# Final residual stage: earlier buffer release for the loads, in-place last add, and first-trip stores taken straight from the preloaded tiles

A Trainium2 kernel in raw Bass, reviewed for correctness before it was run.

## The reference

~~~python
import numpy as np
import jax
import jax.numpy as jnp
def _softmax(x, axis=-1):
    return jax.nn.softmax(x, axis=axis)
def _gelu(x):
    return jax.nn.gelu(x, approximate=True)
def _silu(x):
    return jax.nn.silu(x)
def _sigmoid(x):
    return jax.nn.sigmoid(x)
def _layernorm(x, axis=-1, eps=1e-05):
    m = jnp.mean(x, axis=axis, keepdims=True)
    v = jnp.var(x, axis=axis, keepdims=True)
    return (x - m) / jnp.sqrt(v + eps)
def _scatter_add(tgt, idx, src, axis=0):
    return tgt.at[idx].add(src)
def _segment_sum(src, seg, n):
    return jax.ops.segment_sum(src, seg, n)
kernel_name = 'mk_recurrent_d1_jaxref_r4_57ef6a'
def setup_inputs(seed: int=0):
    np.random.seed(seed)
    _w = jnp.asarray
    def _L0_attn_setup():
        import jax, jax.numpy as jnp
        import numpy as np
        import math
        NUM_HEADS = 8
        EMB = 256
        HEAD_DIM = 128
        B, T = (1, 1024)
        def sinusoidal_pe(T, d, dtype=jnp.float32):
            pos = jnp.arange(T, dtype=dtype)[:, None]
            inv_freq = jnp.exp(-math.log(10000.0) * jnp.arange(0, d, 2, dtype=dtype) / d)
            ang = pos * inv_freq[None, :]
            pe = jnp.zeros((T, d), dtype=dtype)
            pe = pe.at[:, 0::2].set(jnp.sin(ang))
            pe = pe.at[:, 1::2].set(jnp.cos(ang))
            return pe
        key = jax.random.key(seed)
        ks = jax.random.split(key, 6)
        s = lambda fan_in: 1.0 / math.sqrt(fan_in)
        x = jax.random.normal(ks[0], (B, T, EMB), dtype=jnp.float32)
        Wq = jax.random.normal(ks[1], (EMB, NUM_HEADS * HEAD_DIM), dtype=jnp.float32) * s(EMB)
        bq = jax.random.normal(ks[2], (NUM_HEADS * HEAD_DIM,), dtype=jnp.float32) * s(EMB)
        Wkv = jax.random.normal(ks[3], (EMB, 2 * HEAD_DIM), dtype=jnp.float32) * s(EMB)
        bkv = jax.random.normal(ks[4], (2 * HEAD_DIM,), dtype=jnp.float32) * s(EMB)
        Wo = jax.random.normal(ks[5], (NUM_HEADS * HEAD_DIM, EMB), dtype=jnp.float32) * s(NUM_HEADS * HEAD_DIM)
        return {'x': x, 'Wq': Wq, 'bq': bq, 'Wkv': Wkv, 'bkv': bkv, 'Wo': Wo}
    _L0_attn_in = _L0_attn_setup()
    def _L0_ffn_setup():
        import jax, jax.numpy as jnp
        import numpy as np
        NEG_INF = -1e+30
        def _moe_forward(x, router_w, router_b, w1, b1, w2, b2, top_k=2):
            B, S, D = x.shape
            E = router_w.shape[1]
            logits = jnp.einsum('bsd,de->bse', x, router_w) + router_b
            top_vals, top_idx = jax.lax.top_k(logits, top_k)
            keep = jax.nn.one_hot(top_idx, E, dtype=logits.dtype).sum(-2) > 0
            sparse_logits = jnp.where(keep, logits, NEG_INF)
            gating = jax.nn.softmax(sparse_logits, axis=-1)
            xf = x.reshape(-1, D)
            gf = gating.reshape(-1, E)
            h = jax.nn.relu(jnp.einsum('td,edh->eth', xf, w1) + b1[:, None, :])
            y = jnp.einsum('eth,ehd->etd', h, w2) + b2[:, None, :]
            out = jnp.einsum('etd,te->td', y, gf)
            return out.reshape(B, S, D)
        key = jax.random.key(seed)
        ks = jax.random.split(key, 5)
        B, S, D, E, H = (2, 512, 256, 8, 1024)
        scale = 0.02
        return {'x': jax.random.normal(ks[0], (B, S, D), dtype=jnp.float32), 'router_w': jax.random.normal(ks[1], (D, E), dtype=jnp.float32) * scale, 'router_b': jnp.zeros((E,), dtype=jnp.float32), 'w1': jax.random.normal(ks[2], (E, D, H), dtype=jnp.float32) * scale, 'b1': jnp.zeros((E, H), dtype=jnp.float32), 'w2': jax.random.normal(ks[3], (E, H, D), dtype=jnp.float32) * scale, 'b2': jnp.zeros((E, D), dtype=jnp.float32)}
    _L0_ffn_in = _L0_ffn_setup()
    _d = {'L0_attn_x': _L0_attn_in['x'], 'L0_attn_Wq': _L0_attn_in['Wq'], 'L0_attn_bq': _L0_attn_in['bq'], 'L0_attn_Wkv': _L0_attn_in['Wkv'], 'L0_attn_bkv': _L0_attn_in['bkv'], 'L0_attn_Wo': _L0_attn_in['Wo'], 'L0_ffn_router_w': _L0_ffn_in['router_w'], 'L0_ffn_router_b': _L0_ffn_in['router_b'], 'L0_ffn_w1': _L0_ffn_in['w1'], 'L0_ffn_b1': _L0_ffn_in['b1'], 'L0_ffn_w2': _L0_ffn_in['w2'], 'L0_ffn_b2': _L0_ffn_in['b2']}
    _x0 = _d['L0_attn_x']
    _d['L0_attn_x'] = jax.random.normal(jax.random.fold_in(jax.random.key(seed), 1), (4, 1024, 256), dtype=_x0.dtype)
    del _x0
    return _d
def reference(L0_attn_x, L0_attn_Wq, L0_attn_bq, L0_attn_Wkv, L0_attn_bkv, L0_attn_Wo, L0_ffn_router_w, L0_ffn_router_b, L0_ffn_w1, L0_ffn_b1, L0_ffn_w2, L0_ffn_b2):
    def _L0_attn_ref(x, Wq, bq, Wkv, bkv, Wo):
        import jax, jax.numpy as jnp
        import numpy as np
        import math
        NUM_HEADS = 8
        EMB = 256
        HEAD_DIM = 128
        B, T = (1, 1024)
        def sinusoidal_pe(T, d, dtype=jnp.float32):
            pos = jnp.arange(T, dtype=dtype)[:, None]
            inv_freq = jnp.exp(-math.log(10000.0) * jnp.arange(0, d, 2, dtype=dtype) / d)
            ang = pos * inv_freq[None, :]
            pe = jnp.zeros((T, d), dtype=dtype)
            pe = pe.at[:, 0::2].set(jnp.sin(ang))
            pe = pe.at[:, 1::2].set(jnp.cos(ang))
            return pe
        Bsz, Tlen, E = x.shape
        q = (x @ Wq + bq).reshape(Bsz, Tlen, NUM_HEADS, HEAD_DIM)
        kv = x @ Wkv + bkv
        k, v = (kv[..., :HEAD_DIM], kv[..., HEAD_DIM:])
        q = jnp.transpose(q, (0, 2, 1, 3))
        pe = sinusoidal_pe(Tlen, HEAD_DIM, x.dtype)
        q = q + pe[None, None, :, :]
        k = k + pe[None, :, :]
        scale = 1.0 / math.sqrt(HEAD_DIM)
        scores = jnp.einsum('bhqd,bkd->bhqk', q, k) * scale
        causal = jnp.tril(jnp.ones((Tlen, Tlen), dtype=bool))
        scores = jnp.where(causal[None, None, :, :], scores, jnp.finfo(scores.dtype).min)
        probs = jax.nn.softmax(scores, axis=-1)
        attn = jnp.einsum('bhqk,bkd->bhqd', probs, v)
        out = jnp.transpose(attn, (0, 2, 1, 3)).reshape(Bsz, Tlen, NUM_HEADS * HEAD_DIM)
        return out @ Wo
    def _L0_ffn_ref(x, router_w, router_b, w1, b1, w2, b2):
        import jax, jax.numpy as jnp
        import numpy as np
        NEG_INF = -1e+30
        def _moe_forward(x, router_w, router_b, w1, b1, w2, b2, top_k=2):
            B, S, D = x.shape
            E = router_w.shape[1]
            logits = jnp.einsum('bsd,de->bse', x, router_w) + router_b
            top_vals, top_idx = jax.lax.top_k(logits, top_k)
            keep = jax.nn.one_hot(top_idx, E, dtype=logits.dtype).sum(-2) > 0
            sparse_logits = jnp.where(keep, logits, NEG_INF)
            gating = jax.nn.softmax(sparse_logits, axis=-1)
            xf = x.reshape(-1, D)
            gf = gating.reshape(-1, E)
            h = jax.nn.relu(jnp.einsum('td,edh->eth', xf, w1) + b1[:, None, :])
            y = jnp.einsum('eth,ehd->etd', h, w2) + b2[:, None, :]
            out = jnp.einsum('etd,te->td', y, gf)
            return out.reshape(B, S, D)
        return _moe_forward(x, router_w, router_b, w1, b1, w2, b2, top_k=2)
    x = L0_attn_x
    xn = _layernorm(x, axis=-1)
    s = _L0_attn_ref(xn, L0_attn_Wq, L0_attn_bq, L0_attn_Wkv, L0_attn_bkv, L0_attn_Wo)
    g = _silu(_L0_ffn_ref(xn, L0_ffn_router_w, L0_ffn_router_b, L0_ffn_w1, L0_ffn_b1, L0_ffn_w2, L0_ffn_b2))
    x = x + s * g
    return x
_drawn_inputs = setup_inputs
def setup_inputs(seed=0):
    import zlib
    import numpy as np
    out = dict(_drawn_inputs(seed))
    spreads = {'L0_ffn_router_b': (0.0, 0.8), 'L0_ffn_b1': (0.0, 0.8), 'L0_ffn_b2': (0.0, 0.8)}
    factors = {'L0_attn_Wq': 5.256,
     'L0_attn_bq': 8.0,
     'L0_attn_Wkv': 3.946,
     'L0_attn_bkv': 8.0,
     'L0_attn_Wo': 3.833,
     'L0_ffn_router_w': 4.453,
     'L0_ffn_w1': 5.74,
     'L0_ffn_w2': 4.607}
    for name, (base, spread) in spreads.items():
        noise = np.random.default_rng([zlib.crc32(name.encode()), seed]).standard_normal(out[name].shape)
        drawn = base * np.exp(spread * noise) if base else spread * noise
        out[name] = jnp.asarray(drawn.astype(out[name].dtype))
    for name, factor in factors.items():
        out[name] = (out[name] * factor).astype(out[name].dtype)
    return out
~~~

## The kernel before

This version passed the check below.

Parts that the change does not touch are left out, as marked.

~~~python
from contextlib import ExitStack
import numpy as np
import concourse.bass as bass
from concourse import mybir
F32, F16, BF16, I32, U32 = (mybir.dt.float32, mybir.dt.float16, mybir.dt.bfloat16, mybir.dt.int32,
                            mybir.dt.uint32)
ALU, ACT, AX = mybir.AluOpType, mybir.ActivationFunctionType, mybir.AxisListType
ds = bass.ds
P = 128
WS = 64.0
EPS = 1e-5
MASKED = -3.0e38
FAR = -3.0e38
HEADS, HD = 8, 128
BLK = 256
PASSES = ((0, 0), (0, 1), (1, 0))
C_ID, C_MASK, C_UP, C_E = 0, P, 2 * P, 3 * P
def constants(tokens, experts, seq):
    most = tokens // BLK
    blocks = 2 * tokens // BLK + experts - 1
    q, k = np.arange(P)[:, None], np.arange(P)[None, :]
    c = np.concatenate([
# ... lines 23 to 44 left out
def build(nc, x, wq, bq, wkv, bkv, wo, rw, rb, w1, b1, w2, b2, cst, pe, out):
    NB_, T, D = x.shape
    N = NB_ * T
    NT = N // P
    E, _, H = w1.shape
    DC, HT = D // P, H // P
    QT = T // P
    MOST = N // BLK
    NBLK = 2 * N // BLK + E - 1
    FREE = NBLK * BLK // P - 2 * NT
    C_TH, C_BL, C_FR = C_E + E, C_E + E + MOST, C_E + E + MOST + NBLK
    CW = C_FR + FREE
    SC = float(HD) ** -0.25
    ROW = D + 2
    SLOTS = NBLK * BLK
    EARLY = 4
# ... lines 61 to 64 left out
    xp_d = nc.dram_tensor("xn_split", (N, 2 * D), F16, kind="Internal").ap()
    s_d = nc.dram_tensor("attention", (N, D), F32, kind="Internal").ap()
    rows_d = nc.dram_tensor("expert_rows", (SLOTS, ROW), I32, kind="Internal").ap()
    acc_d = nc.dram_tensor("mixture", (N + BLK, D), F32, kind="Internal").ap()
# ... lines 69 to 72 left out
    xT_d = nc.dram_tensor("xn_transposed", (P, 2 * DC, N), F16, kind="Internal").ap()
    def tensors(ctx):
        def pb(name, shape, dt):
            return ctx.enter_context(nc.psum_tensor(name, shape, dt))
        def sem(name):
            return ctx.enter_context(nc.semaphore(name))
# ... lines 79 to 86 left out
    B_Q, B_K = E * HT, E * HT + HEADS
# ... lines 88 to 104 left out
    R = 3
# ... lines 106 to 111 left out
    ld = [whole.enter_context(nc.semaphore(f"ld{i}")) for i in range(R)]
    lt = [whole.enter_context(nc.semaphore(f"lt{i}")) for i in range(R)]
    od_ = [whole.enter_context(nc.semaphore(f"o_dma{j}")) for j in range(4)]
    with ExitStack() as ctx:
# ... lines 116 to 136 left out
        L = sb("L", [P, NT, E], F32)
# ... lines 138 to 189 left out
        def _(eng):
            for dst, src in ((c_sb[:, :], cst), (rw_s[:, :, :], rw.rearrange("(c p) e -> p c e", p=P)),
# ... lines 192 to 194 left out
                             (brow[E * HT + HEADS:, :], bkv.rearrange("(h p) -> h p", p=P))):
                eng.dma_start(dst, src).then_inc(s_c, 16)
            for dst, src in ((wst[:, :].rearrange("p (c n) -> p c n", c=DC), wq.rearrange("(c p) n -> p c n", p=P)),
                             (kvst[:, :, :], wkv.rearrange("(c p) n -> p c n", p=P)),
                             (wst2[:, :].rearrange("p (h n) -> p h n", h=HEADS), wo.rearrange("(h p) n -> p h n", p=P)),
                             (bv[:, :], bkv[HD:2 * HD].partition_broadcast(P)),
                             (pe_sb[:, :], pe)):
                eng.dma_start(dst, src).then_inc(s_w, 16)
            eng.wait_ge(s_z, 1)
            def std(k, sl):
# ... lines 205 to 208 left out
            eng.activation(rw_p[:, 0], rw_s[:, :, :], ACT.Copy, scale=WS).then_inc(s_wh, 1)
            for dst, src in ((id32, C_ID), (id16, C_ID), (idb, C_ID), (maskb, C_MASK), (up16, C_UP)):
                eng.activation(dst[:, :], c_sb[:, src:src + P], ACT.Copy).then_inc(s_cc, 1)
            def his(g):
                sl = slice(g * G4, (g + 1) * G4)
# ... lines 214 to 241 left out
        def _(eng):
# ... lines 243 to 255 left out
            def logits(g):
                eng.wait_ge(s_te, g * 2 + 2)
                eng.wait_ge(s_td, g * 2 + 2)
                src, at = (xTb, 0) if g == 0 else (xT, (g - 1) * T)
                for t in range(G4):
                    k = 0
                    for a, b in PASSES:
                        for c in range(DC):
                            mm = eng.matmul(psL[:, (g * G4 + t) * E:(g * G4 + t + 1) * E],
                                            src[:, 2 * a + c, at + t * P:at + (t + 1) * P],
                                            rw_p[:, b, c, :], start=(k == 0), stop=(k == 3 * DC - 1))
                            k += 1
# ... lines 268 to 279 left out
        def _(eng):
# ... lines 281 to 291 left out
            def variance(g, sl):
                eng.wait_ge(s_bn, g * G4)
                step(eng.tensor_tensor(mv[:, sl, 0], st[:, sl, 1], st[:, sl, 4], ALU.add))
                step(eng.tensor_tensor(rs[:, 1, sl], st[:, sl, 1], st[:, sl, 4], ALU.subtract))
                link(eng.tensor_tensor(rs[:, 2, sl], st[:, sl, 2], st[:, sl, 5], ALU.add))
                step(eng.tensor_scalar(mv[:, sl, 0], mv[:, sl, 0], 0.5, None, ALU.mult))
                link(eng.tensor_tensor(rs[:, 1, sl], rs[:, 1, sl], rs[:, 1, sl], ALU.mult))
                link(eng.tensor_scalar(rs[:, 1, sl], rs[:, 1, sl], 0.25, None, ALU.mult))
                eng.scalar_tensor_tensor(mv[:, sl, 1], rs[:, 2, sl], 1.0 / D, rs[:, 1, sl], ALU.mult, ALU.add).then_inc(s_var, 1)
            def rstd(k, sl):
                eng.wait_ge(s_sd, k)
                step(eng.tensor_scalar(rs[:, 1, sl], mv[:, sl, 1], EPS, None, ALU.add))
                link(eng.reciprocal(rs[:, 2, sl], rs[:, 0, sl]))
                link(eng.tensor_tensor(rs[:, 3, sl], rs[:, 2, sl], rs[:, 2, sl], ALU.mult))
                link(eng.tensor_tensor(rs[:, 3, sl], rs[:, 3, sl], rs[:, 1, sl], ALU.mult))
                link(eng.tensor_scalar(rs[:, 3, sl], rs[:, 3, sl], -0.5, 1.5, ALU.mult, ALU.add))
                link(eng.tensor_tensor(rs[:, 0, sl], rs[:, 2, sl], rs[:, 3, sl], ALU.mult))
            def normalise(g):
# ... lines 310 to 332 left out
            eng.wait_ge(s_wh, 4)
            for dst, src, hi in ((wkv_p[:, 1], kvst[:, :, :], wkv_p[:, 0]),
                                 (wq_p[:, 2048:], wst[:, :], wq_p[:, 0:2048]),
                                 (wo_p[:, 1], wst2[:, :].rearrange("p (h n) -> p h n", h=HEADS), wo_p[:, 0])):
                eng.scalar_tensor_tensor(dst, src, WS, hi, ALU.mult, ALU.subtract).then_inc(s_wl, 1)
            out_of_psum(2)
            out_of_psum(3)
# ... lines 340 to 344 left out
            link(eng.scalar_tensor_tensor(L[:, :, :], psL[:, :].rearrange("p (n e) -> p n e", e=E), 1.0 / WS,
                                          rbb[:, :].unsqueeze(1).to_broadcast([P, NT, E]), ALU.mult, ALU.add))
            src = L
            for i in range(2):
                link(eng.tensor_reduce(m_[i][:, :], src[:, :, :], AX.X, ALU.max))
                link(eng.tensor_tensor(cand[:, :, :], src[:, :, :], wide(m_[i][:, :]), ALU.is_lt))
                link(eng.scalar_tensor_tensor(cand[:, :, :], cand[:, :, :], float(E), ids, ALU.mult, ALU.add))
                link(eng.tensor_reduce(ix[i][:, :], cand[:, :, :], AX.X, ALU.min))
                link(eng.tensor_tensor(oh[i][:, :, :], ids, wide(ix[i][:, :]), ALU.is_equal))
                if i == 0:
                    link(eng.scalar_tensor_tensor(L2[:, :, :], oh[0][:, :, :], FAR, L[:, :, :], ALU.mult, ALU.add))
                    src = L2
            eng.tensor_tensor(M16[:, :].rearrange("p (n e) -> p n e", e=E), oh[0][:, :, :], oh[1][:, :, :],
                              ALU.add).then_inc(s_pick, 1)
            eng.tensor_tensor(ex[:, 2, :], m_[1][:, :], m_[0][:, :], ALU.subtract).then_inc(s_diff, 1)
            eng.wait_ge(s_e, 1)
            link(eng.tensor_scalar(ex[:, 1, :], ex[:, 0, :], 1.0, None, ALU.add))
            link(eng.reciprocal(gate[:, 0, :], ex[:, 1, :]))
            step(eng.tensor_tensor(gate[:, 1, :], ex[:, 0, :], gate[:, 0, :], ALU.mult))
# ... lines 364 to 367 left out
            while by < NT:
                a, b = sc[cur], sc[1 - cur]
                step(eng.tensor_copy(b[:, 0:by, :], a[:, 0:by, :]))
                link(eng.tensor_tensor(b[:, by:, :], a[:, by:, :], a[:, 0:NT - by, :], ALU.add))
                cur, by = 1 - cur, 2 * by
            cnt = sc[cur][:, NT - 1, :]
            cm = cmpb[:, 0:MOST * E].rearrange("p (e k) -> p e k", e=E)
            step(eng.tensor_copy(nbl[:, 1, :], cnt))
            link(eng.tensor_tensor(cm, c_sb[:, C_TH:C_TH + MOST].unsqueeze(1).to_broadcast([P, E, MOST]),
                                   cnt.unsqueeze(2).to_broadcast([P, E, MOST]), ALU.is_lt))
            link(eng.tensor_reduce(nbl[:, 0, :], cm, AX.X, ALU.add))
            link(eng.tensor_copy(se[0][:, :, :], nbl[:, :, :]))
            ce, by = 0, 1
            while by < E:
                a, b = se[ce], se[1 - ce]
                step(eng.tensor_copy(b[:, :, 0:by], a[:, :, 0:by]))
                link(eng.tensor_tensor(b[:, :, by:], a[:, :, by:], a[:, :, 0:E - by], ALU.add))
                ce, by = 1 - ce, 2 * by
            ends = se[ce][:, 0, :]
# ... lines 387 to 389 left out
            link(eng.tensor_tensor(rank[:, :, :], sc[cur][:, :, :], tot[:, :, :], ALU.subtract))
            link(eng.tensor_tensor(rank[:, :, :], rank[:, :, :], psR[:, 0, :].rearrange("p (n e) -> p n e", e=E), ALU.add))
            link(eng.scalar_tensor_tensor(rank[:, :, :], first[:, 0, :].unsqueeze(1).to_broadcast([P, NT, E]), float(BLK),
                                          rank[:, :, :], ALU.mult, ALU.add))
            for i in range(2):
                link(eng.tensor_tensor(cand[:, :, :], oh[i][:, :, :], rank[:, :, :], ALU.mult))
                link(eng.tensor_reduce(ix[i][:, :], cand[:, :, :], AX.X, ALU.add))
                step(eng.tensor_copy(pos[:, i, :], ix[i][:, :]))
            cb = cmpb[:, 0:NBLK * E].rearrange("p (k e) -> p k e", e=E)
            link(eng.tensor_tensor(cb, c_sb[:, C_BL:C_BL + NBLK].unsqueeze(2).to_broadcast([P, NBLK, E]),
                                   ends.unsqueeze(1).to_broadcast([P, NBLK, E]), ALU.is_ge))
            link(eng.tensor_reduce(bf[:, :], cb, AX.X, ALU.add))
            step(eng.tensor_scalar(blk_e[:, :], bf[:, :], float(E - 1), None, ALU.min))
            link(eng.scalar_tensor_tensor(fre[:, :], first[:, 0, :], float(BLK), first[:, 1, :], ALU.mult, ALU.subtract))
# ... lines 404 to 407 left out
            link(eng.tensor_tensor(cf, cf, nbl[:, 1, :].unsqueeze(1).to_broadcast([P, FREE, E]), ALU.mult))
            link(eng.tensor_reduce(frs[:, :], cf, AX.X, ALU.add))
            step(eng.tensor_tensor(free[:, :], frs[:, :], jj, ALU.add))
    with whole:
        attention(nc, locals())
        experts(nc, locals())
def attention(nc, v):
    NB_, T, QT, N, D, DC, E, H = (v[k] for k in ("NB_", "T", "QT", "N", "D", "DC", "E", "H"))
# ... lines 416 to 421 left out
    PRIME = 16
    ORDER = (0, 4, 1, 5, 2, 6, 3, 7)
    CHUNKS = [1 if u < 4 else 2 for u in ORDER]
    CUM = [sum(CHUNKS[:p]) for p in range(9)]
    CH = CUM[8]
    AHEAD_S = (2, 4)
    AHEAD_E = 1
    AHEAD_R = 0
    WC = E * W1 // NT
    LATE = E - EARLY
    PAIRS = sorted(range(QT // 2), key=lambda g: max(ORDER.index(2 * g), ORDER.index(2 * g + 1)))
    ENDS = [max(ORDER.index(2 * g), ORDER.index(2 * g + 1)) for g in PAIRS]
    V = len(PAIRS)
    assert WC == 512 and T == 2 * WC and EARLY * W2 == NT * D
    with ExitStack() as ctx:
        pb, sem = v["tensors"](ctx)
        low = Arena(nc, v["attn_at"])
        sb = low.take
# ... lines 440 to 461 left out
        AGO = [2, 4, 2, 4]
# ... lines 463 to 465 left out
        names = ("a_sc", "a_max", "a_exp", "a_rec", "a_nrm", "a_tr", "a_hi", "a_lo", "a_pv", "a_ah", "a_al",
                 "j_mm", "j_t", "j_hi", "j_lo", "o_mm", "o_cp", "a_pr", "a_waited")
        (sc_, mx_, ex_, rc_, nm_, tr_, hi_, lo_, pv_, ah_, al_, jm_, jt_, jh_, jl_, om_, oc_, primed, waited) = map(sem, names)
        od_ = v["od_"]
        xl_, z_, zi_, fr_, za_ = map(sem, ("x_next", "zero_rows", "zero_ids", "free_rows", "zero_acc"))
        w_l, w_h, w_c, w_u = sem("w_ld"), sem("w_hi"), sem("w_scaled"), sem("w_used")
        l_l = [sem(f"late_ld{i}") for i in range(2)]
        l_h, l_o = sem("late_hi"), sem("late_lo")
        r_l = [sem(f"r_ld{i}") for i in range(2)]
        r_c, r_s = sem("r_copy"), sem("r_scatter")
        JOBS = 4 + 2 * HEADS
        block = ctx.enter_context(nc.Block())
        qoff = HEADS * T
        def prime(eng, sems):
            for s in sems:
                eng.sem_inc(s, PRIME)
            eng.sem_inc(primed, 1)
        def at(h, p):
            return h + p // 8, p % 8
        def piece(n, part):
            return ((w1_p[:, ds(n * WC + part * E * W1, WC)], wst[:, 0:WC]),
                    (w2_p[:, ds(n * (2 * D) + part * D, D)], wst[:, WC:]))
        def ahead(p):
            return [p + a for par, a in enumerate(AHEAD_S) if (p + a) % 2 == par]
        NTH = [p + (1 - 2 * (p % 2)) * (AHEAD_S[1] - AHEAD_S[0] == 2) for p in range(8)]
        AT_FIRST = sorted((p for p in range(max(AHEAD_S)) if p < AHEAD_S[p % 2]), key=lambda p: NTH[p])
        @block.tensor
        def _(eng):
            prime(eng, (sc_, tr_, pv_))
            eng.wait_ge(primed, 4)
            def proj(out, lhs, rhs):
# ... lines 497 to 501 left out
                return mm
            with eng.Fori(0, NB_) as b:
                eng.wait_ge(xl_, b * 16)
                for j in range(2):
# ... lines 506 to 508 left out
                for j in range(2):
# ... lines 510 to 514 left out
                    mm.then_inc(jm_, 1)
                with eng.Fori(0, HEADS // 2) as hh:
                    for j in range(4):
                        eng.wait_ge(jt_, b * JOBS + hh * 4 + (j + 1))
                        proj(bank[j], lambda a, c: wq_p[:, ds(hh * 2 * HD + ((2 * a + c) * HEADS * HD + (j // 2) * HD), HD)],
                             lambda a, c: xTb[:, 2 * a + c, (j % 2) * 512:(j % 2 + 1) * 512]).then_inc(jm_, 1)
                def scores(h, p):
# ... lines 522 to 524 left out
                    for lo in range(0, n, 512):
# ... lines 526 to 528 left out
                        for k, (a, c) in enumerate(PASSES):
                            mm = eng.matmul(o, qp[:, ds(h * T + (a * qoff + u * P), P)], kp[:, c, lo:lo + w],
                                            start=(k == 0), stop=(k == 2 and not last))
                        if last:
# ... lines 533 to 583 left out
                head(0, True, False)
                with eng.Fori(1, HEADS - 1) as h:
                    head(h, False, False)
                head(HEADS - 1, False, True)
# ... lines 588 to 600 left out
        def _(eng):
            prime(eng, (ex_, hi_, ah_, oc_))
            eng.wait_ge(primed, 4)
            with eng.Fori(0, NB_) as b:
                def job(kind, j, jj, h):
                    eng.wait_ge(jt_, b * JOBS + jj)
# ... lines 607 to 612 left out
                    else:
                        eng.activation(qp[:, ds(h * T + (j % 2) * 512, 512)], tmp[:, j, :], ACT.Identity,
                                       bias=bias[:, ds(h + B_Q, 1)]).then_inc(jh_, 1)
                for j in range(4):
                    if j % 2 == 0:
                        eng.wait_ge(od_[j], b * 16)
                    job("kkvv"[j], j, j + 1, None)
                with eng.Fori(0, HEADS // 2) as hh:
                    for j in range(4):
                        job("q", j, hh * 4 + (4 + j + 1), hh * 2 + j // 2)
# ... lines 623 to 636 left out
                def outs(h, n):
                    eng.wait_ge(pv_, b * 8 * V + h * V + (n + 1 + PRIME))
                    eng.activation(qp[:, ds(h * T + PAIRS[n] * 2 * P, 2 * P)], psO[:, 0:2 * P], ACT.Copy).then_inc(ah_, 1)
                def head(h, first, last):
                    for p in range(8):
# ... lines 642 to 649 left out
                        if p == 4:
                            n = b * HEADS + h
                            eng.wait_ge(w_l, n * 32 + 32)
                            for dst, src in piece(n, 0):
                                a = eng.activation(dst, src, ACT.Copy, scale=WS)
                            a.then_inc(w_h, 1)
                for p in range(AHEAD_E):
                    expo(0, p)
                head(0, True, False)
                with eng.Fori(1, HEADS - 1) as h:
                    head(h, False, False)
                head(HEADS - 1, False, True)
# ... lines 662 to 669 left out
        def _(eng):
            prime(eng, (mx_, rc_, lo_, al_))
            eng.wait_ge(primed, 4)
            with eng.Fori(0, NB_) as b:
                def unscale(kind, j, jj, lojj):
                    eng.wait_ge(jm_, b * JOBS + jj)
                    eng.wait_ge(jl_, b * JOBS + lojj)
                    if kind == "v":
                        eng.scalar_tensor_tensor(tmp[:, j, :].rearrange("p (t n) -> p t n", n=P),
                                                 bank[j].rearrange("p (t n) -> p t n", n=P), 1.0 / WS,
                                                 bv[:, :].unsqueeze(1).to_broadcast([P, 4, P]), ALU.mult, ALU.add).then_inc(jt_, 1)
                    else:
                        eng.scalar_tensor_tensor(tmp[:, j, :], bank[j], SC / WS, pe_sb[:, (j % 2) * 512:(j % 2 + 1) * 512],
                                                 ALU.mult, ALU.add).then_inc(jt_, 1)
                def rest(kind, j, jj, h):
                    eng.wait_ge(jh_, b * JOBS + jj)
# ... lines 686 to 691 left out
                    elif kind == "k":
                        eng.scalar_tensor_tensor(kp[:, 1, j * 512:(j + 1) * 512], tmp[:, j, :], bias[:, B_K:B_K + 1],
                                                 kp[:, 0, j * 512:(j + 1) * 512], ALU.add, ALU.subtract).then_inc(jl_, 1)
                    else:
                        eng.scalar_tensor_tensor(qp[:, ds(h * T + (qoff + (j % 2) * 512), 512)], tmp[:, j, :],
                                                 bias[:, ds(h + B_Q, 1)], qp[:, ds(h * T + (j % 2) * 512, 512)],
                                                 ALU.add, ALU.subtract).then_inc(jl_, 1)
                for j in range(4):
                    unscale("kkvv"[j], j, j + 1, 0)
# ... lines 701 to 709 left out
                q_jobs(0, True)
                with eng.Fori(1, HEADS // 2) as hh:
                    q_jobs(hh, False)
                rest("q", 3, JOBS, HEADS - 1)
# ... lines 714 to 730 left out
                def outs(h, n):
                    eng.wait_ge(ah_, b * 8 * V + h * V + (n + 1 + PRIME))
                    at_ = PAIRS[n] * 2 * P
                    eng.tensor_tensor(qp[:, ds(h * T + (qoff + at_), 2 * P)], psO[:, 0:2 * P], qp[:, ds(h * T + at_, 2 * P)],
                                      ALU.subtract).then_inc(al_, 1)
                def head(h, first, last):
# ... lines 737 to 752 left out
                head(0, True, False)
                with eng.Fori(1, HEADS - 1) as h:
                    head(h, False, False)
                head(HEADS - 1, False, True)
# ... lines 757 to 760 left out
            for n in range(LATE):
                e = EARLY + n
                eng.wait_ge(l_l[n % 2], 16 * (n // 2 + 1))
                w = w2_p[:, 2 * e * W2:2 * (e + 1) * W2].rearrange("p (m a w) -> p a m w", a=2, w=D)
                src = w2st[n % 2].rearrange("p (m w) -> p m w", w=D)
                eng.tensor_scalar(w[:, 0], src, WS, None, ALU.mult).then_inc(l_h, 1)
                eng.wait_ge(l_h, n + 1)
                eng.scalar_tensor_tensor(w[:, 1], src, WS, w[:, 0], ALU.mult, ALU.subtract).then_inc(l_o, 1)
        @block.gpsimd
        def _(eng):
            def wait(sem, value):
                eng.wait_ge(sem, value)
                eng.sem_inc(waited, 1)
            prime(eng, (nm_,))
            eng.memset(zrow[:, :, :], 0).then_inc(z_, 1)
# ... lines 776 to 784 left out
            wait(za_, 16)
            with eng.Fori(0, NB_) as b:
                with eng.Fori(0, HEADS) as h:
                    n = b * HEADS + h
                    for p in range(8):
# ... lines 790 to 793 left out
                        if p == 0:
                            wait(r_s, n * 32)
                            for s in range(2):
                                eng.tensor_copy(rowb[s][:, D:D + 1], tok[:, ds(n, 1)]).then_inc(r_c, 1)
                                eng.tensor_copy(rowb[s][:, D + 1:D + 2].bitcast(F32), gate[:, s, ds(n, 1)]).then_inc(r_c, 1)
                                eng.tensor_copy(idx[s][:, :], pos[:, s, ds(n, 1)]).then_inc(r_c, 1)
                        if p in (2, 4):
                            s = p // 2 - 1
# ... lines 802 to 808 left out
                        if p == 7:
                            wait(w_c, n + 1)
                            for (lo, src), (hi, _) in zip(piece(n, 1), piece(n, 0)):
                                a = eng.tensor_tensor(lo, src, hi, ALU.subtract)
                            a.then_inc(w_u, 1)
            wait(r_s, NT * 32)
        @block.sync
        def _(eng):
# ... lines 817 to 821 left out
            def batch(b, last):
                with eng.Fori(0, HEADS // 2) as hh:
                    for par in range(2):
                        n = b * HEADS + hh * 2 + par
                        m = b * (HEADS // 2) + hh
                        eng.wait_ge(r_s, m * 64 + par * 32)
                        for s in range(2):
                            eng.dma_start(rowb[s][:, 0:D].bitcast(F16), xp_v[:, ds(n, 1), :].squeeze(1)).then_inc(r_l[s], 16)
                        eng.wait_ge(w_u, n)
                        eng.dma_start(wst[:, 0:WC], w1v[:, :, par * WC:(par + 1) * WC][ds(m, 1)].squeeze(0)).then_inc(w_l, 16)
                        eng.dma_start(wst[:, WC:], w2f[ds(n, 1)].squeeze(0)).then_inc(w_l, 16)
                if not last:
                    eng.wait_ge(jm_, b * JOBS + JOBS)
                    eng.dma_start(xTb[:, :, :], xT_d[:, :, ds(b * T + T, T)]).then_inc(xl_, 16)
                else:
                    eng.wait_ge(jm_, b * JOBS + JOBS)
# ... lines 838 to 846 left out
                for j in range(4):
                    eng.wait_ge(oc_, b * 4 + (j + 1 + PRIME))
                    eng.dma_start(s_v[:, ds(b * QT + 2 * j, 2), :], orow[:, j, :].rearrange("p (i d) -> p i d", d=D)).then_inc(od_[j], 16)
            eng.wait_ge(fr_, FREE * 16)
            eng.wait_ge(za_, 16)
            with eng.Fori(0, NB_ - 1) as b:
                batch(b, False)
            batch(NB_ - 1, True)
def experts(nc, v):
    N, D, DC, E, H, HT, NT, NBLK, ROW = (v[k] for k in ("N", "D", "DC", "E", "H", "HT", "NT", "NBLK", "ROW"))
# ... lines 857 to 859 left out
    UPS = HT // 2
    G, B = 2, 4
    with ExitStack() as ctx:
        pb, sem = v["tensors"](ctx)
        arena = Arena(nc, v["experts_at"])
        sb = arena.take
# ... lines 866 to 869 left out
        y = [sb(f"y{i}", [P, 2, D], F32) for i in range(R)]
        pre = [sb(f"pre{i}", [P, B * G, D], F32) for i in range(2)]
        psX = pb("psX", [P, 2 * DC, BLK], F16)
        psU = [pb(f"psU{i}", [P, 2, BLK], F32) for i in range(UPS)]
        psY = [pb(f"psY{i}", [P, 2, D], F32) for i in range(R)]
        b_l, p_l = sem("b_l"), sem("pre_ld")
        (xt_, xc_, up_, rl_, hh_, hl_, dn_, yb_, yg_, sc_) = map(sem, (
            "e_xt", "e_xc", "e_up", "e_relu", "e_hi", "e_lo", "e_down", "e_yb", "e_yg", "e_add"))
        primed, waited = sem("e_primed"), sem("e_waited")
        PR = 16
        def prime(eng, sems):
            for s in sems:
                eng.sem_inc(s, PR)
            eng.sem_inc(primed, 1)
        ctx2 = ctx.enter_context(ExitStack())
        block = ctx2.enter_context(nc.Block())
        @block.sync
        def _(eng):
            eng.dma_start(b2b[:, :], b2.rearrange("e d -> (e d)").partition_broadcast(P)).then_inc(b_l, 16)
            eng.wait_ge(primed, 4)
            def load(m, j):
                eng.wait_ge(xt_, m * R + (j - 2 + PR))
                eng.sem_inc(waited, 1)
                eng.dma_start(rowx[j][:, :, :], rows_v[:, ds(m * R * 2 + 2 * j, 2), 0:D]).then_inc(ld[j], 16)
            def tags(m, j):
                eng.wait_ge(sc_, m * R * 32 + (j - 2) * 32)
                eng.sem_inc(waited, 1)
                eng.dma_start(tag[j % R][:, :, :], rows_v[:, ds(m * R * 2 + 2 * j, 2), D:ROW]).then_inc(lt[j % R], 16)
            load(1, 0)
            load(1, 1)
# ... lines 900 to 902 left out
            for o in v["od_"]:
                eng.wait_ge(o, v["NB_"] * 16)
            for dst, src in zip(pre, (v["s_v"], v["xf"])):
                eng.dma_start(dst[:, :, :], src[:, 0:B * G, :]).then_inc(p_l, 16)
            with eng.Fori(2, NBLK // R) as m:
                for j in range(R):
                    load(m, j)
# ... lines 910 to 913 left out
        def _(eng):
            prime(eng, (xt_, up_, dn_))
            eng.wait_ge(primed, 4)
            def expert(m, j):
                return eng.value_load(blk_e[0:1, ds(m * R + j, 1)], min_val=0, max_val=E - 1)
            def turn(m, j):
                eng.wait_ge(ld[j % R], m * 16 + 16 * (j // R + 1))
# ... lines 921 to 927 left out
            def up(m, j):
                e = expert(m, j)
                eng.wait_ge(xc_, m * R + (j + 1 + PR))
                for u in range(UPS):
                    eng.wait_ge(rl_, m * R * UPS + ((j - 1) * UPS + u + 1 + PR))
                    for g in range(2):
                        n = 0
                        for a, b in PASSES:
                            for c in range(DC):
                                mm = eng.matmul(psU[u][:, g, :], w1_p[:, ds(e * W1 + (a * E * W1 + c * H + (2 * u + g) * P), P)],
                                                bxT[j][:, 2 * b + c, :], start=(n == 0), stop=(n == 3 * DC - 1))
                                n += 1
                    mm.then_inc(up_, 1)
            def down(m, j):
# ... lines 942 to 944 left out
                for t in range(2):
                    n = 0
                    for g in range(HT):
                        for a, b in PASSES:
                            mm = eng.matmul(psY[j % R][:, t, :], hp[j % R][:, a, g, t * P:(t + 1) * P],
                                            w2_p[:, ds(e * (2 * W2) + ((2 * g + b) * D), D)],
                                            start=(n == 0), stop=(n == 3 * HT - 1))
                            n += 1
# ... lines 953 to 961 left out
            blocks(0, True, False)
            with eng.Fori(1, NBLK // R - 1) as m:
                blocks(m, False, False)
            blocks(NBLK // R - 1, False, True)
            down(NBLK // R - 1, R - 1)
        @block.scalar
        def _(eng):
            prime(eng, (xc_, rl_))
            eng.wait_ge(primed, 4)
            with eng.Fori(0, NBLK // R) as m:
                for j in range(R):
                    e = eng.value_load(blk_e[0:1, ds(m * R + j, 1)], min_val=0, max_val=E - 1)
                    eng.wait_ge(xt_, m * R + (j + 1 + PR))
                    eng.wait_ge(up_, m * R * UPS + ((j - 2) * UPS + PR))
                    eng.activation(bxT[j][:, :, :], psX[:, :, :], ACT.Copy).then_inc(xc_, 1)
                    for u in range(UPS):
                        eng.wait_ge(up_, m * R * UPS + (j * UPS + u + 1 + PR))
                        eng.wait_ge(hl_, m * R * UPS + ((j - 1) * UPS + u + 1 + PR))
                        for g in range(2):
                            a = eng.activation(h32[u][:, g, :], psU[u][:, g, :], ACT.Relu,
                                               bias=bias[:, ds(e * HT + (2 * u + g), 1)], scale=1.0 / WS)
                        a.then_inc(rl_, 1)
        @block.vector
        def _(eng):
# ... lines 986 to 1003 left out
            def rows(m, j):
                e = eng.value_load(blk_e[0:1, ds(m * R + j, 1)], min_val=0, max_val=E - 1)
                eng.wait_ge(dn_, m * R + (j + 1 + PR))
                if not isinstance(m, int) or m * R + j > 2:
                    eng.wait_ge(sc_, m * R * 32 + (j - 2) * 32)
                for t in range(2):
                    eng.scalar_tensor_tensor(y[j % R][:, t, :], psY[j % R][:, t, :], 1.0 / WS, b2b[:, ds(e * D, D)],
                                             ALU.mult, ALU.add).then_inc(yb_, 1)
            for j in range(R):
                hidden(0, j)
                if j:
                    rows(0, j - 1)
            with eng.Fori(1, NBLK // R) as m:
                for j in range(R):
                    hidden(m, j)
                    rows(m, j - 1)
            rows(NBLK // R - 1, R - 1)
        @block.gpsimd
        def _(eng):
            def wait(sem, value):
                eng.wait_ge(sem, value)
                eng.sem_inc(waited, 1)
            prime(eng, (yg_,))
            wait(primed, 4)
            with eng.Fori(0, NBLK // R) as m:
                for j in range(R):
                    wait(yb_, m * R * 2 + (2 * j + 2 + PR))
                    wait(lt[j], m * 16 + 16)
                    for t in range(2):
                        eng.tensor_scalar(y[j][:, t, :], y[j][:, t, :], tag[j][:, t, 1:2].bitcast(F32), 1.0,
                                          ALU.mult, ALU.mult).then_inc(yg_, 1)
                    wait(yg_, m * R * 2 + (2 * j + 2 + PR))
                    wait(sc_, m * R * 32 + j * 32)
                    for t in range(2):
                        eng.indirect_dma_start(acc_d, bass.IndirectOffsetOnAxis(ap=tag[j][:, t, 0:1].bitcast(U32), axis=0),
                                               y[j][:, t, :], None, compute_op=ALU.add).then_inc(sc_, 16)
            wait(sc_, NBLK * 32)
    xf, of, s_v, acc_v = (v[k] for k in ("xf", "of", "s_v", "acc_v"))
    STEPS = NT // G
    with ExitStack() as ctx:
        pb, sem = v["tensors"](ctx)
        sb = Arena(nc, v["rest_at"]).take
        fb = [sb(f"fb{i}", [P, G, D], F32) for i in range(B)]
        gb = [sb(f"gb{i}", [P, G, D], F32) for i in range(B)]
        sbf = [sb(f"sbf{i}", [P, G, D], F32) for i in range(B)]
        xb = [sb(f"xb{i}", [P, G, D], F32) for i in range(B)]
        f_l = [sem(f"f_ld{i}") for i in range(B)]
        f_o = [sem(f"f_out{i}") for i in range(B)]
        f_g, f_m, f_a, f_w = sem("f_silu"), sem("f_mul"), sem("f_add"), sem("f_waited")
        block = ctx.enter_context(nc.Block())
        @block.sync
        def _(eng):
            for j in range(B):
                eng.dma_start(fb[j][:, :, :], acc_v[:, j * G:(j + 1) * G, :]).then_inc(f_l[j], 16)
            with eng.Fori(1, STEPS // B) as m:
                for j in range(B):
                    eng.wait_ge(f_o[j], m * 16)
                    for dst, src in ((fb, acc_v), (sbf, s_v), (xb, xf)):
                        eng.dma_start(dst[j][:, :, :], src[:, ds(m * B * G + j * G, G), :]).then_inc(f_l[j], 16)
        @block.scalar
        def _(eng):
            with eng.Fori(0, STEPS // B) as m:
                for j in range(B):
                    eng.wait_ge(f_l[j], m * 48 + 16)
                    eng.activation(gb[j][:, :, :], fb[j][:, :, :], ACT.Silu).then_inc(f_g, 1)
        @block.vector
        def _(eng):
            def step(m, j, att, inp):
                eng.wait_ge(f_g, m * B + (j + 1))
                eng.tensor_tensor(gb[j][:, :, :], gb[j][:, :, :], att, ALU.mult).then_inc(f_m, 1)
                eng.wait_ge(f_m, m * B + (j + 1))
                eng.tensor_tensor(xb[j][:, :, :], gb[j][:, :, :], inp, ALU.add).then_inc(f_a, 1)
            for j in range(B):
                step(0, j, *(t[:, j * G:(j + 1) * G, :] for t in pre))
            with eng.Fori(1, STEPS // B) as m:
                for j in range(B):
                    step(m, j, sbf[j][:, :, :], xb[j][:, :, :])
        @block.gpsimd
        def _(eng):
            with eng.Fori(0, STEPS // B) as m:
                for j in range(B):
                    eng.wait_ge(f_a, m * B + (j + 1))
                    eng.sem_inc(f_w, 1)
                    eng.dma_start(of[:, ds(m * B * G + j * G, G), :], xb[j][:, :, :]).then_inc(f_o[j], 16)
            for j in range(B):
                eng.wait_ge(f_o[j], STEPS // B * 16)
_INS = ["L0_attn_x", "L0_attn_Wq", "L0_attn_bq", "L0_attn_Wkv", "L0_attn_bkv", "L0_attn_Wo", "L0_ffn_router_w",
        "L0_ffn_router_b", "L0_ffn_w1", "L0_ffn_b1", "L0_ffn_w2", "L0_ffn_b2"]
def kernel(**inputs):
    import concourse.bacc as _bacc
    from concourse.bass_utils import run_bass_kernel_spmd as _run
    nc = _bacc.Bacc("TRN2", target_bir_lowering=False, num_devices=1)
    arrays, args = {}, []
    def given(name, a):
        arrays[name] = a
        args.append(nc.dram_tensor(name, a.shape, mybir.dt.from_np(a.dtype), kind="ExternalInput").ap())
    for name in _INS:
        given(f"in_{name}", np.ascontiguousarray(inputs[name]))
    shape = tuple(inputs["L0_attn_x"].shape)
    for name, a in zip(("tables", "positions"), constants(shape[0] * shape[1], inputs["L0_ffn_w1"].shape[0], shape[1])):
        given(name, a)
    args.append(nc.dram_tensor("out", shape, F32, kind="ExternalOutput").ap())
    build(nc, *args)
    r = _run(nc, [arrays], core_ids=[0])
    return r.results[0]["out"]
~~~

## The change

The last stage computes x + s * silu(mixture) in four buffer sets. The change lets the sync engine refill a set for trip 1 as soon as its readers have finished, instead of waiting for the previous trip's store. The final add now writes over its own input, so the first trip's result sits in the preloaded `pre[1]` tile and is stored from there under a new semaphore `f_p`. The `xb` buffers are then free from the start, and the loads of trip 1 can overlap the compute and stores of trip 0.

~~~diff
--- before.py
+++ after.py
@@ -1048,17 +1048,19 @@
         sbf = [sb(f"sbf{i}", [P, G, D], F32) for i in range(B)]
         xb = [sb(f"xb{i}", [P, G, D], F32) for i in range(B)]
         f_l = [sem(f"f_ld{i}") for i in range(B)]
         f_o = [sem(f"f_out{i}") for i in range(B)]
-        f_g, f_m, f_a, f_w = sem("f_silu"), sem("f_mul"), sem("f_add"), sem("f_waited")
+        f_g, f_m, f_a, f_w, f_p = map(sem, ("f_silu", "f_mul", "f_add", "f_waited", "f_first_out"))
         block = ctx.enter_context(nc.Block())
         @block.sync
         def _(eng):
             for j in range(B):
                 eng.dma_start(fb[j][:, :, :], acc_v[:, j * G:(j + 1) * G, :]).then_inc(f_l[j], 16)
             with eng.Fori(1, STEPS // B) as m:
                 for j in range(B):
-                    eng.wait_ge(f_o[j], m * 16)
+                    eng.wait_ge(f_g, m * B + (j + 1 - B))
+                    eng.wait_ge(f_m, m * B + (j + 1 - B))
+                    eng.wait_ge(f_o[j], m * 16 - 16)
                     for dst, src in ((fb, acc_v), (sbf, s_v), (xb, xf)):
                         eng.dma_start(dst[j][:, :, :], src[:, ds(m * B * G + j * G, G), :]).then_inc(f_l[j], 16)
         @block.scalar
         def _(eng):
@@ -1071,23 +1073,28 @@
             def step(m, j, att, inp):
                 eng.wait_ge(f_g, m * B + (j + 1))
                 eng.tensor_tensor(gb[j][:, :, :], gb[j][:, :, :], att, ALU.mult).then_inc(f_m, 1)
                 eng.wait_ge(f_m, m * B + (j + 1))
-                eng.tensor_tensor(xb[j][:, :, :], gb[j][:, :, :], inp, ALU.add).then_inc(f_a, 1)
+                eng.tensor_tensor(inp, gb[j][:, :, :], inp, ALU.add).then_inc(f_a, 1)
             for j in range(B):
                 step(0, j, *(t[:, j * G:(j + 1) * G, :] for t in pre))
             with eng.Fori(1, STEPS // B) as m:
                 for j in range(B):
                     step(m, j, sbf[j][:, :, :], xb[j][:, :, :])
         @block.gpsimd
         def _(eng):
-            with eng.Fori(0, STEPS // B) as m:
+            def store(m, j, src, done):
+                eng.wait_ge(f_a, m * B + (j + 1))
+                eng.sem_inc(f_w, 1)
+                eng.dma_start(of[:, ds(m * B * G + j * G, G), :], src).then_inc(done, 16)
+            for j in range(B):
+                store(0, j, pre[1][:, j * G:(j + 1) * G, :], f_p)
+            with eng.Fori(1, STEPS // B) as m:
                 for j in range(B):
-                    eng.wait_ge(f_a, m * B + (j + 1))
-                    eng.sem_inc(f_w, 1)
-                    eng.dma_start(of[:, ds(m * B * G + j * G, G), :], xb[j][:, :, :]).then_inc(f_o[j], 16)
+                    store(m, j, xb[j][:, :, :], f_o[j])
+            eng.wait_ge(f_p, B * 16)
             for j in range(B):
-                eng.wait_ge(f_o[j], STEPS // B * 16)
+                eng.wait_ge(f_o[j], (STEPS // B - 1) * 16)
 _INS = ["L0_attn_x", "L0_attn_Wq", "L0_attn_bq", "L0_attn_Wkv", "L0_attn_bkv", "L0_attn_Wo", "L0_ffn_router_w",
         "L0_ffn_router_b", "L0_ffn_w1", "L0_ffn_b1", "L0_ffn_w2", "L0_ffn_b2"]
 def kernel(**inputs):
     import concourse.bacc as _bacc
~~~

## The check

The check is the build for the chip, then a run in the instruction-level simulator with its race detector on. The run must end, and the outputs must be finite and agree with the reference within bounds. The ways it can end:

A. it passes
B. a data race: two accesses to the same memory (SBUF, PSUM or DRAM) that nothing orders, a PSUM bank conflict among them
C. a semaphore race: a wait that different increments can meet, or an increment or clear that is not ordered with a wait and can change what the wait sees
D. deadlock or hang: instructions wait on each other for ever, whether the build finds the cycle, the simulator stops, or the run times out
E. NaN or inf turns up in an output or on the way
F. wrong values: finite, but they differ from the reference by more than the check allows
G. a read of memory that was never written or still holds another tile's data, or an access out of bounds
H. the build refuses the kernel: no space, an operand or instruction that the hardware rules do not allow, or a check of the builder such as low-precision accumulation
I. the chip stops the program with an error

## The review, before the run

Sizes: N = 4096, so NT = 32. With G = 2 and B = 4, STEPS = 16 and m runs 0..3. Trip 0 takes s and x from `pre`; trips 1 to 3 take them from `sbf` and `xb`.

**Loads, buffer by buffer, for trip m and set j**
- `fb[j]`: last read by Silu(m-1, j). `eng.wait_ge(f_g, m * B + (j + 1 - B))` asks for exactly that increment. Safe.
- `sbf[j]`: last read by the multiply of (m-1, j). The wait on `f_m` with the same value covers it. Safe.
- `xb[j]`: the add now updates it in place and the store then reads it. `eng.wait_ge(f_o[j], m * 16 - 16)` gives 0, 16, 32 at m = 1, 2, 3. `f_o[j]` now counts only stores of trips 1 and up, so m = 2 waits for store (1, j). At m = 1 nothing in this stage has used `xb[j]`. Safe.

**`gb[j]`, the buffer that no load touches**
- Silu(m, j) writes it, the multiply reads and rewrites it, and the add reads it last.
- The scalar engine's only wait is `eng.wait_ge(f_l[j], m * 48 + 16)`. Any protection of the old `gb[j]` must therefore come through sync's waits before it issues the loads.
- Before the change, sync waited for `f_o[j]` at m * 16. A finished store implies a finished add (`f_a`), so `gb[j]` was free.
- At m = 2 and 3 this still holds: store (m-1, j) waited on `f_a` for (m-1, j).
- At m = 1 it does not. Sync waits for f_g ≥ j + 1, f_m ≥ j + 1 and f_o[j] ≥ 0, and the last is no wait at all.
- f_m ≥ j + 1 says that the multiply (0, j) is done. The add (0, j) is issued after that same value: `eng.wait_ge(f_m, m * B + (j + 1))`, then `eng.tensor_tensor(inp, gb[j][:, :, :], inp, ALU.add)`.
- Take j = 0. `f_m` reaches 1, and the vector engine may start add(0, 0), which reads `gb[0]`. Sync may meanwhile issue the three loads. When `f_l[0]` reaches 64, scalar runs Silu(1, 0), which overwrites `gb[0]`.
- No semaphore leads from add(0, 0) to Silu(1, 0). `f_a` is waited on only by gpsimd, and `f_p` only at the end of gpsimd's stream. Scalar's own program order adds only earlier Silus. The same gap exists for j = 1, 2, 3.
- In time, three DMAs of about 2 µs fixed cost each (the Trainium skill's page "DMA: Bandwidth & Descriptors") would normally outlast an add of 512 fp32 columns. The values would probably come out right, but elapsed time is not an ordering.

**Checked and found safe**
- `pre[1]` slices: the add writes exactly over its own input, and the store waits on `f_a`. Nothing reloads `pre` in this stage.
- The earlier fill of `pre` is ordered as it was for the old read of the same tiles.
- `f_p`: four stores of 16, waited for once at 64. `f_o[j]`: three stores of 16, waited for at 48. Both totals match.
- `f_l[j]`: 16 + 48m at trip m. Refills start only after `f_g` shows that the previous total was consumed, so no wait can be met by a later load.
- Same-engine multiply to add on `gb[j]` keeps its `f_m` wait.
- Deadlock: trip 0 needs only the initial `fb` loads, and each of sync's later waits names an earlier trip. There is no cycle.
- Output ranges, slice shapes and arithmetic are unchanged, and `ds(0 + j * G, G)` matches the `pre` slice. One more semaphore is no pressure.

**Least trust:** the reuse of `gb[j]` between trip 0 and trip 1. Sync would need `f_a` in place of `f_m`, or scalar would need its own wait on `f_a`.

Chances: A 8%, B 86%, C 2%, D 1%, E 0.5%, F 1%, G 0.5%, H 0.5%, I 0.5%.

Forecast: B

## The result

The version failed with a data race.

~~~text
RaceCondition: Single-core race (core 0)
WRITE(gb0_8509) without proper synchronization with prior op READ(gb0_8509) which is DVE instruction #1743, but this WRITE is only synchronized with DVE instructions through #1742.
Prior Instruction I-8621 : DVE TensorTensor wait:S[f_mul]>=1 out=[dt.float32@pre1_3857_set:[[2048, 128], [1, 512]]] in=[dt.float32@gb0_8509_set:[[512, 128], [1, 512]], dt.float32@pre1_3857_set:[[2048, 128], [1, 512]]] op=AluOpType.add  update:S[f_add]++1
Current Instruction I-8607 : ACT Activation wait:S[f_ld0]>=R[Activation_tmp_8604] out=[dt.float32@gb0_8509_set:[[512, 128], [1, 512]]] in=[dt.float32@fb0_8505_set:[[512, 128], [1, 512]], 0, 1, 0] func=ActivationFunctionType.Silu  update:S[f_silu]++1
~~~

## The repair

A later version passed the same check. Against the failing version:

~~~diff
--- before.py
+++ after.py
@@ -1058,22 +1058,27 @@
             with eng.Fori(1, STEPS // B) as m:
                 for j in range(B):
                     eng.wait_ge(f_g, m * B + (j + 1 - B))
                     eng.wait_ge(f_m, m * B + (j + 1 - B))
                     eng.wait_ge(f_o[j], m * 16 - 16)
                     for dst, src in ((fb, acc_v), (sbf, s_v), (xb, xf)):
                         eng.dma_start(dst[j][:, :, :], src[:, ds(m * B * G + j * G, G), :]).then_inc(f_l[j], 16)
         @block.scalar
         def _(eng):
-            with eng.Fori(0, STEPS // B) as m:
+            def silu(m, j):
+                eng.wait_ge(f_l[j], m * 48 + 16)
+                eng.activation(gb[j][:, :, :], fb[j][:, :, :], ACT.Silu).then_inc(f_g, 1)
+            for j in range(B):
+                silu(0, j)
+            with eng.Fori(1, STEPS // B) as m:
                 for j in range(B):
-                    eng.wait_ge(f_l[j], m * 48 + 16)
-                    eng.activation(gb[j][:, :, :], fb[j][:, :, :], ACT.Silu).then_inc(f_g, 1)
+                    eng.wait_ge(f_a, m * B + (j + 1 - B))
+                    silu(m, j)
         @block.vector
         def _(eng):
             def step(m, j, att, inp):
                 eng.wait_ge(f_g, m * B + (j + 1))
                 eng.tensor_tensor(gb[j][:, :, :], gb[j][:, :, :], att, ALU.mult).then_inc(f_m, 1)
                 eng.wait_ge(f_m, m * B + (j + 1))
                 eng.tensor_tensor(inp, gb[j][:, :, :], inp, ALU.add).then_inc(f_a, 1)
             for j in range(B):
                 step(0, j, *(t[:, j * G:(j + 1) * G, :] for t in pre))
~~~

## Why

The fault lies in the reuse of `gb[j]` between trip 0 and trip 1 of the last stage. Silu(m, j) writes that buffer, the multiply rewrites it, and the final add reads it last.

The scalar engine has a single wait before its write, `eng.wait_ge(f_l[j], m * 48 + 16)`. It knows about the vector engine only what sync knew when it issued the loads that raise `f_l[j]`.

Before the change sync waited with `eng.wait_ge(f_o[j], m * 16)`. At m = 1 that is 16, the completed store of (0, j). That store had waited on `f_a` for add(0, j), so the old chain ran add, `f_a`, store, `f_o[j]`, load, `f_l[j]`, Silu.

The change replaced this with three waits. At m = 1, j = 0 they ask for f_g ≥ 1, f_m ≥ 1 and f_o[0] ≥ 0:
- The third is met at once, because trip 0 now stores under `f_p`.
- f_m ≥ 1 is raised by the multiply (0, 0), not by the add that follows it.
- The add itself starts on that same value of `f_m`, so sync's loads and the add are released together.
- Three loads bring `f_l[0]` from 16 to 64, which is the target at m = 1, and Silu(1, 0) may then write `gb[0]` with nothing to show that add(0, 0) has read it.

The message says this. The prior instruction is an add with `wait:S[f_mul]>=1`, output in `pre1`, input `gb0`, update `S[f_add]++1`. In this stage only the adds of trip 0 write `pre1`, and the value 1 belongs to j = 0, so it is add(0, 0).

The current instruction is a Silu on `gb0` behind `f_ld0`. Its wait value sits in a register. Silu(0, 0) is ordered before the add through `f_g`, and at m = 2 and 3 `f_o[0]` covers the previous add, so the write fits Silu(1, 0). "Only synchronized with DVE instructions through #1742" fits the multiply directly before the add #1743.

The same count leaves j = 1, 2, 3 open at m = 1, since f_m ≥ j + 1 covers add(0, j-1) but not add(0, j). The run stopped at the first report, so those are read from the code.

The line that cures it is `eng.wait_ge(f_a, m * B + (j + 1 - B))` before `silu(m, j)`. At m = 1, j = 0 it asks for f_a ≥ 1, which only add(0, 0) supplies, and at j = 3 it asks for 4. The add must have completed before the scalar engine writes, so this is a true ordering and does not merely quiet the check. It adds no cycle, because every Silu that add(m-1, j) needs stands earlier in the scalar stream.

The helper `silu` and the peeled trip 0 carry no ordering of their own. Peeling keeps the new wait out of m = 0, where its target would be -3 to 0 and there is nothing to wait for. The sync waits stay as they were, and still protect `fb`, `sbf` and `xb`.

Waiting on `f_a` in sync in place of `f_m` would also close the gap by the same chain (not run). Whether the values would have been wrong in this run is not settled, since it ended before any comparison.

## On a chip

The ordering is missing on the chip too: if the add ran late, Silu(1, j) would overwrite `gb[j]` under it and trip 0's rows would come out wrong with no error. In ordinary timing harm is unlikely: the Trainium skill's page "VectorE: DVE Perf Modes" puts an fp32 add of 512 columns at about 0.69 µs, and its page "DMA: Bandwidth & Descriptors" gives a DMA about 2 µs of fixed cost, fitted on the GpSimd path, while these loads are issued from sync. This rests on the code and those two pages; no chip run is shown.

## The review in hindsight

The review named the fault, the buffer and the two instructions that the tool later reported. The deciding step was to ask about the buffer that no load fills: "Any protection of the old `gb[j]` must therefore come through sync's waits before it issues the loads." It then put m = 1 into all three new waits, found `f_o[j]` ≥ 0 to be "no wait at all", and saw that `f_m` is raised before the add.

It also showed why m = 2 and 3 remain covered, so the gap was pinned to one trip. It declined to let DMA time stand in for an ordering. One of its two suggested remedies, a wait on `f_a` in the scalar stream, is the one the repair uses.

## What to carry to other kernels

When a wait on a late event, such as a finished store, is replaced by waits on earlier events, list every buffer that the old wait protected, including those that the waiting engine never touches itself. Here the store's completion had also guarded a scratch buffer of two other engines. Evaluate each new wait at the first trip: a target of 0 orders nothing. If a buffer has several readers, check that the waits before its next write cover every one of them, the last included.
